# A change to a kernel

A Trainium2 kernel in raw Bass. Each change is traced through the code before it is run; then its result is given, and at the end why.

## The inputs

From the reference program:

~~~python
kernel_name = 'mk_gnn_ffn_d1_gnn_r8_648e0a'
~~~

The reference program's inputs, by name, type and shape:

~~~text
x: float32 [6250, 256]
src: int32 [106250]
dst: int32 [106250]
L0_gnn_Wq: float32 [256, 25]
L0_gnn_bq: float32 [25]
L0_gnn_Wk: float32 [256, 25]
L0_gnn_bk: float32 [25]
L0_ffn_gamma: float32 [256]
L0_ffn_beta: float32 [256]
L0_ffn_Wr: float32 [256, 8]
L0_ffn_br: float32 [8]
L0_ffn_W1: float32 [8, 256, 512]
L0_ffn_b1: float32 [8, 512]
L0_ffn_W2: float32 [8, 512, 256]
L0_ffn_b2: float32 [8, 256]
~~~

## The kernel

This version passes the check below. Parts that the changes do not touch are left out, as marked.

~~~python
import concourse.bass as bass
from concourse import mybir
from contextlib import ExitStack
F32 = mybir.dt.float32
BF16 = mybir.dt.bfloat16
I32 = mybir.dt.int32
I16 = mybir.dt.int16
U32 = mybir.dt.uint32
ALU = mybir.AluOpType
ACT = mybir.ActivationFunctionType
X_AXIS = mybir.AxisListType.X
AT_LEAST = "sem-ge"
P = 128
N = 6250
D = 256
S = 25
E_IN = 106250
NE = 8
H = 512
EPS = 1e-5
NT = -(-N // P)
LAST = N - (NT - 1) * P
CH = 7
NCH = NT // CH
CHROWS = CH * P
NULL_T = NT
NTX = NT + 1
PAD_DST = NT * P - 1
G = 4
GE = G * P
NG = -(-E_IN // GE)
GP = NG // 2
FULLP = E_IN // (2 * GE)
RESTE = E_IN - FULLP * 2 * GE
BAND = P // G
ROW = D + 1 + S
W1COLS = D + 1
XSLOTS = 8
ISLOTS = 8
AHEAD = 8
ICOLS = 80
ITEMS = P * ICOLS
TBITS = 64
BIG = 1e30
DK = 5.0
CAP = 6528
ST = 256
MROW = D + 4
XE_ROWS = NE * CAP
OUT_ROWS = N + ST
def build(nc, x, src, dst, Wq, bq, Wk, bk, gamma, beta, Wr, br, W1, b1, W2, b2, out):
    ctx = ExitStack()
    with ctx:
        def sb(name, shape, dt=F32):
            return ctx.enter_context(nc.sbuf_tensor(name, shape, dt))
        def sem(name):
            return ctx.enter_context(nc.semaphore(name))
        ctx.enter_context(nc.allow_non_contiguous_dma(reason="small columns of weights"))
        rows_dram = nc.dram_tensor("rows_dram", (NT * P, ROW), F32, kind="Internal").ap()
        item_dram = nc.dram_tensor("item_dram", (ITEMS,), I16, kind="Internal").ap()
        xe_dram = nc.dram_tensor("xe_dram", (XE_ROWS, MROW), F32, kind="Internal").ap()
# ... lines 62 to 65 left out
        dstcol = sb("dstcol", [P, NG, G])
        ident = sb("ident", [P, P])
        pen = sb("pen", [P, P], BF16)
# ... lines 69 to 75 left out
        vmask = sb("vmask", [P, 1])
        tail = sb("tail", [P, 2, MROW])
        wqk = sb("wqk", [P, 2, 2 * S])
        bqk = sb("bqk", [P, 2 * S])
        bkcol = sb("bkcol", [S, 1])
        wr = sb("wr", [P, 2, NE])
        brb = sb("brb", [P, NE])
        wrg = sb("wrg", [P, 2, NE])
        lbias = sb("lbias", [P, NE])
        betas = sb("betas", [P, 2, P])
        gcol = sb("gcol", [P, 2])
        bcol = sb("bcol", [P, 2])
        epsc = sb("epsc", [P, 2])
        arena_b = sb("arena_b", [P, 2 * NTX * P])
        kT = arena_b[:, 0:NTX * P]
        iota_n = arena_b[:, NTX * P:2 * NTX * P]
        w1s = arena_b[:, 0:2048].rearrange("p (e c h) -> p e c h", e=2, c=2)
        w2s = arena_b[:, 2048:4096].rearrange("p (e c d) -> p e c d", e=2, c=4)
        b2b = arena_b[:, 4096:6144].rearrange("p (e d) -> p e d", e=NE)
# ... lines 95 to 111 left out
        xlT = sb("xlT", [P, 2, 2, P])
# ... lines 113 to 129 left out
        ilist = sb("ilist", [ICOLS, P], I16)
        incl_i = sb("incl_i", [1, NG + 3], I32)
        idx = sb("idx", [P, ISLOTS, G], I32)
        kts = sb("kts", [S, P])
        qs = sb("qs", [P, G, BAND])
        qT = sb("qT", [BAND, G, P])
        mask = sb("mask", [P, 2, G, P], BF16)
        prob = sb("prob", [P, GE])
        probT = sb("probT", [P, GE])
        mx = sb("mx", [P, 1])
        mnew = sb("mnew", [P, 1])
        nbias = sb("nbias", [P, 2])
        mdiff = sb("mdiff", [P, 2])
        alpha = sb("alpha", [P, 2])
# ... lines 144 to 168 left out
        wtok = sb("wtok", [P, 2])
        tokB = sb("tokB", [P, 2], I32)
        b1e = sb("b1e", [P, 4])
        pb = [ctx.enter_context(nc.psum_tensor(f"pb{i}", [P, 512], F32)) for i in range(8)]
        score_bank = [pb[1], pb[4]]
        sums_bank = [pb[3], pb[5]]
        hidden_bank = [pb[1], pb[2], pb[5], pb[6]]
        s_cst = sem("s_cst"); s_zero = sem("s_zero"); s_wl = sem("s_wl"); s_x = sem("s_x")
        s_xf = [sem(f"s_xf{i}") for i in range(2)]; s_edge = sem("s_edge")
        s_id = sem("s_id"); s_iota = sem("s_iota"); s_grpd = sem("s_grpd"); s_gs = sem("s_gs")
# ... lines 179 to 181 left out
        s_st = sem("s_st"); s_mv = sem("s_mv"); s_ln = sem("s_ln"); s_rs = sem("s_rs"); s_xl = sem("s_xl")
        s_accw = sem("s_accw"); s_tp = sem("s_tp"); s_ev = sem("s_ev"); s_qk = sem("s_qk"); s_kt = sem("s_kt")
        s_qks = sem("s_qks"); s_q = sem("s_q"); s_m0 = sem("s_m0"); s_rw = sem("s_rw"); s_code = sem("s_code")
        s_it = sem("s_it")
        s_idx = [sem(f"s_idx{i}") for i in range(ISLOTS)]
        s_g = [sem(f"s_g{i}") for i in range(XSLOTS)]
        xg_free = sem("xg_free"); xg_ready = sem("xg_ready")
        s_qs = sem("s_qs"); s_qt = sem("s_qt"); s_qTs = sem("s_qTs"); s_kts = sem("s_kts"); s_mask = sem("s_mask")
        s_sc = sem("s_sc"); s_mx = sem("s_mx"); s_mn = sem("s_mn"); s_nb = sem("s_nb"); s_md = sem("s_md")
        s_ms = sem("s_ms"); s_p = sem("s_p"); s_al = sem("s_al"); s_pt = sem("s_pt"); s_pts = sem("s_pts")
        s_pv = sem("s_pv"); s_acc = sem("s_acc")
# ... lines 193 to 207 left out
        def col(ap, i, n=1):
            return ap[:, bass.ds(i, n)]
        item_words = item_row[:, :].bitcast(I32)
        def kept(eng, value, low, high):
            return eng.snap(eng.to_reg(value), donate=True, min_val=low, max_val=high)
        def item_reader(eng, k):
            words, known = {}, {}
            def field(j, shift, bits, high, scale=1):
                w = j // 2
                if w not in words:
                    words[w] = eng.value_load(item_words[0:1, bass.ds(k * 2 + w, 1)], min_val=0, max_val=2 ** 30 - 1)
                if (j, shift, bits) not in known:
                    value = (words[w] >> (16 * (j % 2) + shift)) & bits
                    known[j, shift, bits] = kept(eng, value * scale if scale > 1 else value, 0, high * scale)
                return known[j, shift, bits]
            return (lambda j: field(j, 0, TBITS - 1, NULL_T), lambda j: field(j, 6, 255, NG - 1),
                    lambda j: field(j, 6, XSLOTS - 1, XSLOTS - 1, scale=G))
        def quad_count(eng):
            return eng.value_load(incl_i[0:1, NG:NG + 1], min_val=NG // 4, max_val=NG * NT // 4)
        def last_quad(eng):
            return eng.value_load(incl_i[0:1, NG + 1:NG + 2], min_val=NG // 4 - 1, max_val=NG * NT // 4)
        def counter(eng, k):
            known = {}
            def number(j):
                if j not in known:
                    known[j] = 4 * k + j if isinstance(k, int) else eng.to_reg(k * 4 + j)
                return known[j]
            return number
        def expert_ends(eng, e):
            lo = eng.value_load(eend[0:1, bass.ds(e, 1)], min_val=0, max_val=NE * 25)
            hi = eng.value_load(eend[0:1, bass.ds(e + 1, 1)], min_val=1, max_val=NE * 25)
            return lo, hi
        def x_tiles(ap, lo, n):
            return ap[bass.ds(lo, n * P), :].rearrange("(t p) d -> p t d", p=P)
        @block.sync
        def _(sp):
# ... lines 244 to 269 left out
            def give_back(g, v):
                done = sp.value_load(incl_i[0:1, bass.ds(g, 1)], min_val=1, max_val=NG * NT)
                sp.wait_ge(s_pv, done)
                sp.sem_inc(xg_free, 1)
                sp.dma_start(idx[:, (v + AHEAD) % ISLOTS, :], srccol[:, bass.ds(g + AHEAD, 1), :].rearrange("p o g -> p (o g)"))\
                    .then_inc(s_idx[(v + AHEAD) % ISLOTS], 16)
            def load_x(c, b, last=False):
                if not last:
                    sp.dma_start(xr[:, b, :, :], x_tiles(x, c * CHROWS, CH)).then_inc(a_x[b], 16)
                else:
                    sp.dma_start(xr[:, b, 0:CH - 1, :], x_tiles(x, c * CHROWS, CH - 1)).then_inc(a_x[b], 16)
                    sp.dma_start(xr[0:LAST, b, CH - 1, :], x[(NT - 1) * P:N, :]).then_inc(a_x[b], 16)
# ... lines 282 to 285 left out
                for v in range(ISLOTS):
                    give_back(k * ISLOTS + v, v)
            n_items = kept(sp, quad_count(sp) * 4, NG, ITEMS)
            sp.wait_ge(s_acc, n_items + 1)
            sp.sem_inc(tk_s, 1)
            sp.wait_ge(s_qs, n_items + 3)
            sp.sem_inc(tk_s, 1)
            def store_x2(c, b, k, last=False):
                sp.wait_ge(a_x2, CH * (c + 1))
                if not last:
                    sp.dma_start(x_tiles(out, c * CHROWS, CH), xr[:, b, :, :]).then_inc(a_o[b], 16)
                else:
                    sp.dma_start(x_tiles(out, c * CHROWS, CH - 1), xr[:, b, 0:CH - 1, :]).then_inc(a_o[b], 16)
                    sp.dma_start(out[(NT - 1) * P:N, :], xr[0:LAST, b, CH - 1, :]).then_inc(a_o[b], 16)
# ... lines 300 to 348 left out
        def _(g):
            def cst(ins):
                ins.then_inc(s_cst, 1)
# ... lines 352 to 370 left out
            g.iota(itemidx[:, :], [[P, ICOLS]], base=0, channel_multiplier=1,
                   allow_small_or_imprecise_dtypes=True).then_inc(s_id, 1)
            g.iota(iota8[:, :], [[1, NE]], base=0, channel_multiplier=0,
                   allow_small_or_imprecise_dtypes=True).then_inc(s_id, 1)
            g.iota(ecap[:, :], [[CAP, NE]], base=0, channel_multiplier=0,
                   allow_small_or_imprecise_dtypes=True).then_inc(s_id, 1)
            g.iota(tok[:, :], [[P, NT]], base=0, channel_multiplier=1,
                   allow_small_or_imprecise_dtypes=True).then_inc(s_id, 1)
            g.memset(kT[:, NT * P:NTX * P], 0.0).then_inc(s_id, 1)
            g.memset(acc[:, NULL_T, :], 0.0).then_inc(s_id, 1)
            g.memset(m_all[:, NULL_T:NTX], 0.0).then_inc(s_id, 1)
            g.iota(iota_n, [[1, NTX * P]], base=0, channel_multiplier=0,
                   allow_small_or_imprecise_dtypes=True).then_inc(s_iota, 1)
            g.sem_inc(s_accw, 2)
            def keep(c, b):
                g.wait_ge(s_xl, CH * (c + 1))
                g.sem_inc(tk_g, 1)
                g.tensor_copy(acc[:, bass.ds(c * CH, CH), :], xlr[:, b, :, :]).then_inc(s_accw, 1)
# ... lines 389 to 416 left out
            def load_w(e, b):
                g.dma_start(w1s[:, b, :, :], W1[bass.ds(e, 1), :, :].rearrange("o (c p) h -> p (o c) h", p=P)).then_inc(b_w[b], 16)
                g.dma_start(w2s[:, b, :, :], W2[bass.ds(e, 1), :, :].rearrange("o (c p) d -> p (o c) d", p=P)).then_inc(b_w[b], 16)
            n_items = kept(g, quad_count(g) * 4, NG, ITEMS)
            g.wait_ge(s_acc, n_items + 1)
            g.sem_inc(tk_g, 1)
            load_w(0, 0)
            load_w(1, 1)
            def scatter(c, b, k, last=False):
                g.wait_ge(a_slot, c + 1)
                g.sem_inc(tk_g, 1)
                for u in range(CH):
                    n = LAST if last and u == CH - 1 else P
                    for r in range(2):
                        g.indirect_dma_start(
                            out=xe_dram[:, :], in_=rows[0:n, b, u, :], in_offset=None,
                            out_offset=bass.IndirectOffsetOnAxis(ap=slots[0:n, b, r, u:u + 1], axis=0))\
                            .then_inc(a_sc[b], 16)
# ... lines 435 to 442 left out
            def add_rows(e):
                lo, hi = expert_ends(g, e)
                with g.Fori(lo, hi) as i:
                    for k in range(2):
                        g.wait_ge(b_yb, i * 2 + k + 1)
                        g.sem_inc(tk_g, 1)
                        g.indirect_dma_start(
                            out=out[:, :], in_=ybuf[:, k, :], in_offset=None,
                            out_offset=bass.IndirectOffsetOnAxis(ap=tokB[:, k:k + 1], axis=0),
                            compute_op=ALU.add).then_inc(b_sc, 16)
                        g.wait_ge(b_sc, i * 32 + 16 * (k + 1))
                        g.sem_inc(b_t if k else tk_g, 1)
# ... lines 455 to 461 left out
        def _(v):
# ... lines 463 to 465 left out
            v.memset(qs[:, :, :], 0.0).then_inc(s_v0, 1)
            v.memset(xlr[:, :, :, D:W1COLS], 1.0).then_inc(s_v0, 1)
            v.memset(epsc[:, 0:1], EPS).then_inc(s_v0, 1)
            v.memset(epsc[:, 1:2], EPS * EPS).then_inc(s_v0, 1)
            v.memset(zero8[:, :], 0.0).then_inc(s_v0, 1)
            v.memset(asg[:, :, :], 0.0).then_inc(s_v0, 1)
            v.memset(eend[:, :], 0).then_inc(s_v0, 1)
            v.sem_inc(s_qks, 2)
            v.sem_inc(s_acc, 1)
            v.memset(stepw[:, :], 0.0).then_inc(s_v0, 1)
            v.memset(icode[:, :], 0.0).then_inc(s_v0, 1)
            v.wait_ge(s_edge, 64)
            for k in range(2):
                v.tensor_copy(rawf[0:GP, k, :], raw_i[0:GP, k, :]).then_inc(s_rawf, 1)
            v.wait_ge(s_rawf, 2)
            dg = rawf[0:GP, 1, :].rearrange("p (h n) -> p h n", h=2)
            v.tensor_reduce(gmin[0:GP, :], dg, axis=X_AXIS, op=ALU.min).then_inc(s_eng0, 1)
            v.tensor_reduce(gmax[0:GP, :], dg, axis=X_AXIS, op=ALU.max).then_inc(s_eng0, 1)
            v.wait_ge(s_eng0, 2)
            v.tensor_copy(ghl[0:GP, 0, :], gmax[0:GP, :]).then_inc(s_eng0, 1)
            v.tensor_copy(ghl[0:GP, 1, :], gmin[0:GP, :]).then_inc(s_eng0, 1)
            v.wait_ge(s_eng0, 4)
            v.tensor_scalar(ghl[0:GP, :, :], ghl[0:GP, :, :], 7, None, ALU.arith_shift_right).then_inc(s_eng0, 1)
            v.wait_ge(s_eng0, 5)
            v.tensor_copy(ghf[0:GP, 1, :], ghl[0:GP, 1, :]).then_inc(s_eng0, 1)
            v.tensor_tensor(ghf[0:GP, 0, :], ghl[0:GP, 0, :], ghl[0:GP, 1, :], ALU.subtract).then_inc(s_eng0, 1)
            v.wait_ge(s_eng0, 7)
            v.tensor_scalar(ghf[0:GP, 0, :], ghf[0:GP, 0, :], 1.0, None, ALU.add).then_inc(s_grp, 1)
            v.wait_ge(s_grp, 1)
            v.wait_ge(s_id, 13)
            for k in range(2):
                for h in range(2):
                    v.tensor_scalar(diag[0:GP, 2 * k + h, :], ident[0:GP, 0:GP], ghf[0:GP, k, h:h + 1], None, ALU.mult)\
                        .then_inc(s_grpd, 1)
            v.wait_ge(s_zero, 3)
            def node_tile(t):
                return acc[:, bass.ds(t, 1), 0:D].rearrange("p o d -> p (o d)")
            def statistics_0(c, b):
                for u in range(CH):
                    v.bn_stats(st[:, b, u, :], node_tile(c * CH + u)).then_inc(s_st, 1)
                v.wait_ge(s_st, CH * (c + 1))
                v.sem_inc(tk_v, 1)
                for u in range(CH):
                    v.bn_aggr(mv[:, b, u, :], st[:, b, u, :]).then_inc(s_mv, 1)
            def normalise_0(c, b):
                v.wait_ge(s_tp, CH * (c + 1))
                v.sem_inc(tk_v, 1)
                v.wait_ge(s_accw, c + 1)
                v.sem_inc(tk_v, 1)
                v.wait_ge(s_rs, c + 1)
                v.sem_inc(tk_v, 1)
                for u in range(CH):
                    v.tensor_scalar(xlr[:, b, u, 0:D], node_tile(c * CH + u), mv[:, b, u, 0:1], rstd[:, b, u:u + 1],
                                    ALU.subtract, ALU.mult).then_inc(s_xl, 1)
            def add_biases(c, b):
                made = CH * c + CH if isinstance(c, int) else v.to_reg(c * CH + CH)
                v.tensor_tensor(qk_all[:, bass.ds(c * CH, CH), :],
                                pb[2 + b][:, 0:CH * 2 * S].rearrange("p (u s) -> p u s", u=CH),
                                bqk[:, :].unsqueeze(1).to_broadcast([P, CH, 2 * S]), ALU.add)\
                    .wait_op(s_qk, made, AT_LEAST).then_inc(s_qks, 1)
# ... lines 526 to 532 left out
            for k in range(2):
                v.tensor_copy(cntb[:, k, :].rearrange("p (q h) -> p h q", h=2),
                              pb[3][:, k * 2 * GP:(k + 1) * 2 * GP].rearrange("p (h q) -> p h q", h=2)).then_inc(s_grpd, 1)
            v.wait_ge(s_wl, 16 * 9)
            with v.Fori(0, NCH // 2 - 1) as k:
                for b in range(2):
                    c = 2 * k + b
# ... lines 540 to 593 left out
            v.wait_ge(s_accw, 2 + NCH)
            v.wait_ge(s_kt, 2 + 2 * NCH)
            v.wait_ge(s_ir, 16)
            v.wait_ge(s_iota, 1)
            v.wait_ge(s_id, 13)
            v.tensor_reduce(m_all[:, 0:NT], prod[:, :, :], axis=X_AXIS, op=ALU.add).then_inc(s_m0, 1)
            v.wait_ge(s_m0, 1)
            def edge_mask(i, t, gr):
                v.tensor_tensor(mask[:, i % 2, :, :],
                                iota_n[:, bass.ds(t * P, P)].unsqueeze(1).to_broadcast([P, G, P]),
                                dstcol[:, bass.ds(gr, 1), :].rearrange("p o j -> p (o j)").unsqueeze(2).to_broadcast([P, G, P]),
                                ALU.not_equal).then_inc(s_mask, 1)
            def add_sums(i, t, done):
                a = acc[:, bass.ds(t, 1), :].rearrange("p o d -> p (o d)")
                v.scalar_tensor_tensor(out=a, in0=a, scalar=alpha[:, i % 2:i % 2 + 1], in1=sums_bank[i % 2][:, 0:W1COLS],
                                       op0=ALU.mult, op1=ALU.add).wait_op(s_pv, done, AT_LEAST).then_inc(s_acc, 1)
            def maximum(i, tile, done):
                v.wait_ge(s_sc, done)
                v.tensor_reduce(mx[:, :], score_bank[i % 2][:, :], axis=X_AXIS, op=ALU.max).then_inc(s_mx, 1)
                v.tensor_tensor(mnew[:, :], m_all[:, bass.ds(tile(i), 1)], mx[:, :], ALU.max)\
                    .wait_op(s_mx, done, AT_LEAST).then_inc(s_mn, 1)
                v.wait_ge(s_mn, done)
                v.tensor_scalar(nbias[:, i % 2:i % 2 + 1], mnew[:, :], -1.0 / DK, None, ALU.mult).then_inc(s_nb, 1)
            def keep_maximum(i, t, before, done):
                m = m_all[:, bass.ds(t, 1)]
                ins = v.tensor_tensor(mdiff[:, i % 2:i % 2 + 1], m, mnew[:, :], ALU.subtract)
                if before is not None:
                    ins.wait_op(s_al, before, AT_LEAST)
                ins.then_inc(s_md, 1)
                v.tensor_tensor(m, m, mnew[:, :], ALU.max).wait_op(s_md, done, AT_LEAST).then_inc(s_ms, 1)
            def quad(k):
                cnt = counter(v, k)
                tile, group, _ = item_reader(v, k)
                for i in range(4):
                    first = isinstance(k, int) and i == 0
                    edge_mask(i + 2, tile(i + 2), group(i + 2))
                    maximum(i + 1, tile, cnt(i + 2))
                    if not first:
                        add_sums(i - 1, tile(i - 1), cnt(i))
                    keep_maximum(i + 1, tile(i + 1), None if first else cnt(i), cnt(i + 2))
# ... lines 634 to 642 left out
            n_items = kept(v, n_quads * 4, NG, ITEMS)
            last_tile, all_sums = item_reader(v, last_quad(v))[0](3), v.to_reg(n_items)
            add_sums(3, last_tile, all_sums)
            v.wait_ge(s_acc, n_items + 1)
            v.sem_inc(tk_v, 1)
            def statistics(c, b, loaded):
                t0 = c * CH
                v.reciprocal(rl[:, :], acc[:, bass.ds(t0, CH), D:W1COLS].rearrange("p u o -> p (u o)")).then_inc(a_rl, 1)
                v.wait_ge(a_x[b], loaded)
                v.wait_ge(a_rl, c + 1)
                v.sem_inc(tk_v, 1)
                for u in range(CH):
                    v.scalar_tensor_tensor(out=xr[:, b, u, :], in0=acc[:, bass.ds(t0 + u, 1), 0:D].rearrange("p o d -> p (o d)"),
                                           scalar=rl[:, u:u + 1], in1=xr[:, b, u, :],
                                           op0=ALU.mult, op1=ALU.add).then_inc(a_x2, 1)
                for u in range(CH):
                    v.wait_ge(a_x2, CH * c + u + 1)
                    v.bn_stats(st[:, 0, u, :], xr[:, b, u, :]).then_inc(a_st, 1)
                v.wait_ge(a_st, CH * (c + 1))
                v.sem_inc(tk_v, 1)
                for u in range(CH):
                    v.bn_aggr(mv[:, 0, u, :], st[:, 0, u, :]).then_inc(a_mv, 1)
            def normalise(c, b, scattered):
                v.wait_ge(a_sc[b], scattered * 16 * 2 * CH)
                v.sem_inc(tk_v, 1)
                v.wait_ge(a_rs, c + 1)
                for u in range(CH):
                    v.tensor_scalar(rows[:, b, u, 0:D], xr[:, b, u, :], mv[:, 0, u, 0:1], rstd[:, 0, u:u + 1],
                                    ALU.subtract, ALU.mult).then_inc(a_xn, 1)
            STEPS = 17
            def route(c, b, last=False):
                n = [0]
                def step(ins):
                    ins.then_inc(a_v, 1)
                    n[0] += 1
                def steps():
                    return c * STEPS + n[0]
# ... lines 680 to 725 left out
                v.wait_ge(a_v, steps())
                v.tensor_copy(slots[:, b, :, :], slotf[:, :, :]).then_inc(a_slot, 1)
                assert n[0] == STEPS + last, n[0]
            v.wait_ge(s_id, 13)
            v.tensor_copy(ebase[:, :], ecap[:, :]).then_inc(a_cnt, 1)
            v.wait_ge(a_cnt, 1)
            for h in range(2):
                v.tensor_scalar(wrg[:, h, :], wr[:, h, :], gcol[:, h:h + 1], None, ALU.mult).then_inc(a_wr, 1)
                v.tensor_copy(betas[:, h, :], bcol[:, h:h + 1].to_broadcast([P, P])).then_inc(a_wr, 1)
            statistics(0, 0, 16)
            normalise(0, 0, 0)
# ... lines 737 to 766 left out
            def meta(ready):
                v.wait_ge(b_rl, ready)
                v.tensor_copy(metaA[:, :, :], xrows[:, :, D:MROW]).then_inc(b_meta, 1)
# ... lines 770 to 799 left out
        def _(a):
            a.preload_act_table_set("natural_log_exp_and_others")
            a.sem_inc(s_kt, 2)
            for o, i in ((wqk[:, :, 0:S], Wq.rearrange("(c p) s -> p c s", p=P)),
# ... lines 804 to 808 left out
                         (gcol[:, :], gamma.rearrange("(c p) -> p c", p=P)),
                         (bcol[:, :], beta.rearrange("(c p) -> p c", p=P))):
                a.dma_start(o, i).then_inc(s_wl, 16)
            a.dma_start(bkcol[:, :], bk.rearrange("(s o) -> s o", o=1)).then_inc(s_wl, 16)
            a.wait_ge(s_wl, 16 * 9)
            a.wait_ge(s_v0, 9)
            def inverse_std(c, b):
                a.wait_ge(s_mv, CH * (c + 1))
                nc.scalar.activation(lnv[:, b, :], mv[:, b, :, 1], ACT.Ln, bias=epsc[:, 0:1]).then_inc(s_ln, 1)
                a.wait_ge(s_ln, c + 1)
                nc.scalar.activation(rstd[:, b, :], lnv[:, b, :], ACT.Exp, scale=-0.5).then_inc(s_rs, 1)
            def copy_keys(c, lo, n, bank):
                a.wait_ge(s_qk, CH * c + lo + n)
                a.sem_inc(tk_a, 1)
                nc.scalar.activation(kT[0:S, bass.ds((c * CH + lo) * P, n * P)], bank[0:S, 0:n * P], ACT.Identity,
                                     bias=bkcol[:, :]).then_inc(s_kt, 1)
            def chunk_0(c, b, first=False, last=False):
                for u in range(CH):
                    a.wait_ge(s_tp, 2 * CH + c * CH + u + 1)
                    nc.scalar.copy(xlT[:, (7 * b + u) % 2, :, :].rearrange("p c n -> p (c n)"),
                                   pb[(7 * b + u) % 2][:, 0:D]).then_inc(s_ev, 1)
                    if u == 1 and not first:
                        copy_keys(c - 1, 4, CH - 4, pb[5])
                    if u == 1 and not last:
                        inverse_std(c + 1, 1 - b)
                    if u == CH - 2:
                        copy_keys(c, 0, 4, pb[4])
# ... lines 836 to 850 left out
            a.wait_ge(s_m0, 1)
            a.wait_ge(s_kt, 2 + 2 * NCH)
            def copy_k(t):
                nc.scalar.copy(kts[:, :], kT[0:S, bass.ds(t * P, P)]).then_inc(s_kts, 1)
            def copy_q(ready, slot):
                a.wait_ge(xg_ready, ready)
                a.sem_inc(tk_a, 1)
                nc.scalar.copy(qs[:, :, 0:S], xg[:, bass.ds(slot, G), W1COLS:ROW]).then_inc(s_qs, 1)
            def copy_qT(ahead):
                a.wait_ge(s_qt, ahead)
                for j in range(G):
                    nc.scalar.copy(qT[:, j, :], pb[0][j * BAND:(j + 1) * BAND, 0:P]).then_inc(s_qTs, 1)
            def exponentials(i, done):
                a.wait_ge(s_nb, done)
                nc.scalar.activation(prob[:, :], score_bank[i % 2][:, :], ACT.Exp, bias=nbias[:, i % 2:i % 2 + 1],
                                     scale=1.0 / DK).then_inc(s_p, 1)
            def scale_and_copy(i, done):
                a.wait_ge(s_md, done)
                nc.scalar.activation(alpha[:, i % 2:i % 2 + 1], mdiff[:, i % 2:i % 2 + 1], ACT.Exp, scale=1.0 / DK)\
                    .then_inc(s_al, 1)
                a.wait_ge(s_pt, done)
                nc.scalar.copy(probT[:, :], pb[2][:, :]).then_inc(s_pts, 1)
            def quad(k):
                cnt = counter(a, k)
                tile, group, slot = item_reader(a, k)
                for i in range(4):
                    ready, q_slot = a.to_reg(group(i + 3) + 1), slot(i + 3)
                    exponentials(i, cnt(i + 1))
                    copy_qT(cnt(i + 3))
                    copy_q(ready, q_slot)
                    copy_k(tile(i + 2))
                    scale_and_copy(i, cnt(i + 1))
# ... lines 883 to 891 left out
                quad(k)
            n_items = kept(a, n_quads * 4, NG, ITEMS)
            a.preload_act_table_set("natural_log_exp_and_others")
            a.wait_ge(s_acc, n_items + 1)
            a.sem_inc(tk_a, 1)
            def both_stds(c):
                a.wait_ge(a_mv, CH * (c + 1))
                nc.scalar.activation(lnv[:, 0, :], mv[:, 0, :, 1], ACT.Ln, bias=epsc[:, 1:2], scale=1.0 + EPS).then_inc(a_ln, 1)
                a.wait_ge(a_ln, c + 1)
                nc.scalar.activation(rstd[:, 0, :], lnv[:, 0, :], ACT.Exp, scale=-0.5).then_inc(a_rs, 1)
            def chunk_a(c, b, last=False):
                for u in range(CH):
                    w = (7 * b + u) % 2
                    a.wait_ge(a_tp, c * CH + u + 1)
                    nc.scalar.copy(xnT[:, w, :, :].rearrange("p c n -> p (c n)"), pb[4 + w][:, 0:D]).then_inc(a_ev, 1)
                if not last:
                    both_stds(c + 1)
                a.wait_ge(a_df, c + 1)
                nc.scalar.activation(ex[:, :], tdiff[:, :], ACT.Exp).then_inc(a_ex, 1)
# ... lines 911 to 918 left out
            def xT_copy(ready):
                a.wait_ge(b_xt, ready)
                for h in range(2):
                    nc.scalar.activation(xT[:, h, :], pb[0][:, h * ST:(h + 1) * ST], ACT.Identity,
                                         bias=bcol[:, h:h + 1], scale=gcol[:, h:h + 1]).then_inc(b_xe, 1)
            xT_copy(1)
            with a.Fori(0, NE) as e:
# ... lines 926 to 931 left out
                with a.Fori(lo, hi) as i:
                    rows_ready = [a.to_reg(i * 4 + m + 1) for m in range(4)]
                    ready = a.to_reg(i + 2)
                    for m in range(4):
                        a.wait_ge(b_h, rows_ready[m])
                        nc.scalar.activation(hT[:, m, :], hidden_bank[m][:, 0:ST], ACT.Gelu,
                                             bias=b1e[:, m:m + 1]).then_inc(b_g, 1)
                    xT_copy(ready)
        @block.tensor
        def _(pe):
            mm = nc.tensor.matmul
            pe.wait_ge(s_id, 13)
            pe.wait_ge(s_rawf, 2)
            pe.sem_inc(s_tp, 2 * CH)
            for h in range(2):
# ... lines 947 to 955 left out
                last = mm(pb[3][:, k * GP:(k + 1) * GP], ones[0:GP, :], diag[0:GP, k, :], start=True, stop=True,
                          skip_group_check=True)
            last.then_inc(s_grpb, 1)
            pe.wait_ge(s_wl, 16 * 9)
            def transposes_0(c, b, u):
                pe.wait_ge(s_xl, c * CH + u + 1)
                for h in range(2):
                    last = nc.tensor.transpose(pb[(7 * b + u) % 2][:, h * P:(h + 1) * P], xlr[:, b, u, h * P:(h + 1) * P],
                                               ident[:, :])
                last.then_inc(s_tp, 1)
            def products_0(c, b, u):
                w = (7 * b + u) % 2
                keys = pb[4][0:S, u * P:(u + 1) * P] if u < 4 else pb[5][0:S, (u - 4) * P:(u - 3) * P]
                pe.wait_ge(s_ev, c * CH + u + 1)
                for h in range(2):
                    mm(pb[2 + b][:, u * 2 * S:(u + 1) * 2 * S], xlT[:, w, h, :], wqk[:, h, :], start=h == 0, stop=h == 1,
                       skip_group_check=True)
                for h in range(2):
                    last = mm(keys, wqk[:, h, S:2 * S], xlT[:, w, h, :], start=h == 0, stop=h == 1, skip_group_check=True)
                last.then_inc(s_qk, 1)
            def chunk_0(c, b):
                transposes_0(c, b, 0)
                transposes_0(c, b, 1)
                pe.wait_ge(s_qks, c + 1)
                pe.sem_inc(tk_p, 1)
                pe.wait_ge(s_kt, c * 2 + 1)
                pe.sem_inc(tk_p, 1)
                for u in range(CH):
                    if u == 4:
                        pe.wait_ge(s_kt, c * 2 + 2)
                        pe.sem_inc(tk_p, 1)
                    products_0(c, b, u)
                    if u + 2 < CH:
                        transposes_0(c, b, u + 2)
# ... lines 990 to 993 left out
            pe.wait_ge(s_ec, 4)
            nc.tensor.transpose(pb[6][0:ICOLS, 0:P], icode[:, :], ident[:, :]).then_inc(s_it, 1)
            chunk_0(NCH - 1, 0)
            def q_transposes(ahead):
                pe.wait_ge(s_qs, ahead)
                nc.tensor.transpose(pb[0][:, 0:P], qs[:, :, :].rearrange("p j s -> p (j s)"), ident[:, :]).then_inc(s_qt, 1)
            def scores(i, done):
                pe.wait_ge(s_mask, done)
                for j in range(G):
                    mm(score_bank[i % 2][:, j * P:(j + 1) * P], mask[:, i % 2, j, :], pen[:, :], start=j == 0, stop=False)
                pe.wait_ge(s_kts, done)
                mm(score_bank[i % 2][:, :], kts[:, :], qT[0:S, :, :].rearrange("s j n -> s (j n)"), start=False, stop=True)\
                    .then_inc(s_sc, 1)
            def prob_transposes(done):
                pe.wait_ge(s_p, done)
                for j in range(G):
                    last = nc.tensor.transpose(pb[2][:, j * P:(j + 1) * P], prob[:, j * P:(j + 1) * P], ident[:, :])
                last.then_inc(s_pt, 1)
            def sums(i, slot, done):
                for j in range(G):
                    last = mm(sums_bank[i % 2][:, 0:W1COLS], probT[:, j * P:(j + 1) * P],
                              xg[:, bass.ds(slot + j, 1), 0:W1COLS].rearrange("p o d -> p (o d)"),
                              start=j == 0, stop=j == G - 1)
                    if j == 0:
                        last.wait_op(s_pts, done, AT_LEAST)
                last.then_inc(s_pv, 1)
            def quad(k):
                cnt = counter(pe, k)
                _, _, slot = item_reader(pe, k)
                for i in range(4):
                    first = isinstance(k, int) and i == 0
                    scores(i + 1, cnt(i + 2))
                    if not first:
                        before, made = slot(i - 1), cnt(i)
                    q_transposes(cnt(i + 3))
                    if not first:
                        sums(i - 1, before, made)
                    prob_transposes(cnt(i + 1))
            pe.wait_ge(s_m0, 1)
            n_quads = quad_count(pe)
            q_transposes(1)
# ... lines 1035 to 1038 left out
                quad(k)
            n_items = kept(pe, n_quads * 4, NG, ITEMS)
            last_slot, all_made = item_reader(pe, last_quad(pe))[2](3), pe.to_reg(n_items)
            sums(3, last_slot, all_made)
            pe.wait_ge(s_acc, n_items + 1)
            pe.sem_inc(tk_p, 1)
            pe.wait_ge(a_wr, 4)
            for h in range(2):
                last = mm(pb[3][:, 0:NE], betas[:, h, :], wr[:, h, :], start=h == 0, stop=h == 1)
            last.then_inc(a_lb, 1)
            def transposes_a(c, b, u):
                pe.wait_ge(a_xn, c * CH + u + 1)
                for h in range(2):
                    last = nc.tensor.transpose(pb[4 + (7 * b + u) % 2][:, h * P:(h + 1) * P],
                                               rows[:, b, u, h * P:(h + 1) * P], ident[:, :])
                last.then_inc(a_tp, 1)
            def logits(c, b, u):
                pe.wait_ge(a_ev, c * CH + u + 1)
                for h in range(2):
                    last = mm(pb[6][:, 64 * b + u * NE:64 * b + (u + 1) * NE], xnT[:, (7 * b + u) % 2, h, :], wrg[:, h, :],
                              start=h == 0, stop=h == 1, skip_group_check=True)
                last.then_inc(a_lg, 1)
# ... lines 1061 to 1079 left out
            def x_transposes(loaded, taken=None):
                pe.wait_ge(b_rl, loaded)
                for k in range(2):
                    for h in range(2):
                        if k == 1 and h == 0 and taken is not None:
                            pe.wait_ge(b_ys, taken)
                        last = nc.tensor.transpose(pb[0][:, h * ST + k * P:h * ST + (k + 1) * P],
                                                   xrows[:, k, h * P:(h + 1) * P], ident[:, :])
                last.then_inc(b_xt, 1)
# ... lines 1089 to 1114 left out
_INS = ['x', 'src', 'dst', 'L0_gnn_Wq', 'L0_gnn_bq', 'L0_gnn_Wk', 'L0_gnn_bk', 'L0_ffn_gamma', 'L0_ffn_beta',
        'L0_ffn_Wr', 'L0_ffn_br', 'L0_ffn_W1', 'L0_ffn_b1', 'L0_ffn_W2', 'L0_ffn_b2']
def kernel(**inputs):
# ... lines 1118 to 1123 left out
    for name in _INS:
        a = _np.ascontiguousarray(inputs[name])
        arrays[f"in_{name}_dram"] = a
        args.append(nc.dram_tensor(f"in_{name}_dram", a.shape, _mybir.dt.from_np(a.dtype), kind="ExternalInput").ap())
    args.append(nc.dram_tensor("out_0_dram", (OUT_ROWS, D), _mybir.dt.float32, kind="ExternalOutput").ap())
# ... lines 1129 to 1132 left out
~~~

## The check

Each version is built for the chip and then run in the instruction-level simulator with its race detector on. The run must end, and the outputs must be finite and agree with the reference within bounds. A version can fail by a data race, a semaphore race, a deadlock, NaN or inf, wrong values, a read of memory that it has not written, or a refusal by the build. The simulator fills memory that was never written with NaN and refuses most reads of bytes that still belong to an earlier tile. The race detector takes semaphore waits and drains, with what follows from them, as order. Queue order serves between TensorE's matmuls and transposes, except in the row-tile case below; on another engine it does not order a compute instruction's write after an earlier compute instruction's read, whatever the distance. It also counts as data races, when nothing orders them, two engines on one PSUM bank and 32-partition quadrant, reads included; two matmuls from different row tiles of one tiling mode into one bank and quadrant; and two Pool instructions in which different Q7 cores both read or both write the same 16 partitions, the cores being counted from each operand's start partition. A wait on an engine's compute instruction covers its earlier compute instructions. Most reads of SBUF or PSUM bytes last written under another tensor's name are refused, padding included.

## Change 1, to the kernel above

~~~diff
--- before.py
+++ after.py
@@ -9,6 +9,7 @@
 ALU = mybir.AluOpType
 ACT = mybir.ActivationFunctionType
 X_AXIS = mybir.AxisListType.X
+XY_AXIS = mybir.AxisListType.XY
 AT_LEAST = "sem-ge"
 P = 128
 N = 6250
@@ -76,8 +77,9 @@
         vmask = sb("vmask", [P, 1])
         tail = sb("tail", [P, 2, MROW])
         wqk = sb("wqk", [P, 2, 2 * S])
+        wk4 = sb("wk4", [P, 2, G, BAND])
         bqk = sb("bqk", [P, 2 * S])
-        bkcol = sb("bkcol", [S, 1])
+        bkcol = sb("bkcol", [P, 1])
         wr = sb("wr", [P, 2, NE])
         brb = sb("brb", [P, NE])
         wrg = sb("wrg", [P, 2, NE])
@@ -86,9 +88,10 @@
         gcol = sb("gcol", [P, 2])
         bcol = sb("bcol", [P, 2])
         epsc = sb("epsc", [P, 2])
-        arena_b = sb("arena_b", [P, 2 * NTX * P])
+        arena_b = sb("arena_b", [P, 9816])
         kT = arena_b[:, 0:NTX * P]
-        iota_n = arena_b[:, NTX * P:2 * NTX * P]
+        iota_p = sb("iota_p", [P, P])
+        first_node = sb("first_node", [P, NTX])
         w1s = arena_b[:, 0:2048].rearrange("p (e c h) -> p e c h", e=2, c=2)
         w2s = arena_b[:, 2048:4096].rearrange("p (e c d) -> p e c d", e=2, c=4)
         b2b = arena_b[:, 4096:6144].rearrange("p (e d) -> p e d", e=NE)
@@ -130,12 +133,12 @@
         ilist = sb("ilist", [ICOLS, P], I16)
         incl_i = sb("incl_i", [1, NG + 3], I32)
         idx = sb("idx", [P, ISLOTS, G], I32)
-        kts = sb("kts", [S, P])
+        kts = sb("kts", [P, P])
         qs = sb("qs", [P, G, BAND])
-        qT = sb("qT", [BAND, G, P])
+        qT = sb("qT", [P, P])
         mask = sb("mask", [P, 2, G, P], BF16)
         prob = sb("prob", [P, GE])
-        probT = sb("probT", [P, GE])
+        probT = sb("probT", [P, 2, GE])
         mx = sb("mx", [P, 1])
         mnew = sb("mnew", [P, 1])
         nbias = sb("nbias", [P, 2])
@@ -169,9 +172,10 @@
         wtok = sb("wtok", [P, 2])
         tokB = sb("tokB", [P, 2], I32)
         b1e = sb("b1e", [P, 4])
-        pb = [ctx.enter_context(nc.psum_tensor(f"pb{i}", [P, 512], F32)) for i in range(8)]
-        score_bank = [pb[1], pb[4]]
-        sums_bank = [pb[3], pb[5]]
+        ps = ctx.enter_context(nc.psum_tensor("pb", [P, 8 * 512], F32))
+        pb = [ps[:, i * 512:(i + 1) * 512] for i in range(8)]
+        score_banks = ps[:, 4 * 512:8 * 512].rearrange("p (j n) -> p j n", j=G)[:, :, 0:P]
+        sums_bank = [pb[3], pb[1]]
         hidden_bank = [pb[1], pb[2], pb[5], pb[6]]
         s_cst = sem("s_cst"); s_zero = sem("s_zero"); s_wl = sem("s_wl"); s_x = sem("s_x")
         s_xf = [sem(f"s_xf{i}") for i in range(2)]; s_edge = sem("s_edge")
@@ -182,7 +186,7 @@
         s_st = sem("s_st"); s_mv = sem("s_mv"); s_ln = sem("s_ln"); s_rs = sem("s_rs"); s_xl = sem("s_xl")
         s_accw = sem("s_accw"); s_tp = sem("s_tp"); s_ev = sem("s_ev"); s_qk = sem("s_qk"); s_kt = sem("s_kt")
         s_qks = sem("s_qks"); s_q = sem("s_q"); s_m0 = sem("s_m0"); s_rw = sem("s_rw"); s_code = sem("s_code")
-        s_it = sem("s_it")
+        s_it = sem("s_it"); s_wz = sem("s_wz")
         s_idx = [sem(f"s_idx{i}") for i in range(ISLOTS)]
         s_g = [sem(f"s_g{i}") for i in range(XSLOTS)]
         xg_free = sem("xg_free"); xg_ready = sem("xg_ready")
@@ -286,7 +290,7 @@
                 for v in range(ISLOTS):
                     give_back(k * ISLOTS + v, v)
             n_items = kept(sp, quad_count(sp) * 4, NG, ITEMS)
-            sp.wait_ge(s_acc, n_items + 1)
+            sp.wait_ge(s_acc, n_items + 2)
             sp.sem_inc(tk_s, 1)
             sp.wait_ge(s_qs, n_items + 3)
             sp.sem_inc(tk_s, 1)
@@ -376,10 +380,11 @@
                    allow_small_or_imprecise_dtypes=True).then_inc(s_id, 1)
             g.iota(tok[:, :], [[P, NT]], base=0, channel_multiplier=1,
                    allow_small_or_imprecise_dtypes=True).then_inc(s_id, 1)
-            g.memset(kT[:, NT * P:NTX * P], 0.0).then_inc(s_id, 1)
             g.memset(acc[:, NULL_T, :], 0.0).then_inc(s_id, 1)
             g.memset(m_all[:, NULL_T:NTX], 0.0).then_inc(s_id, 1)
-            g.iota(iota_n, [[1, NTX * P]], base=0, channel_multiplier=0,
+            g.iota(iota_p[:, :], [[1, P]], base=0, channel_multiplier=0,
+                   allow_small_or_imprecise_dtypes=True).then_inc(s_iota, 1)
+            g.iota(first_node[:, :], [[P, NTX]], base=0, channel_multiplier=0,
                    allow_small_or_imprecise_dtypes=True).then_inc(s_iota, 1)
             g.sem_inc(s_accw, 2)
             def keep(c, b):
@@ -418,7 +423,7 @@
                 g.dma_start(w1s[:, b, :, :], W1[bass.ds(e, 1), :, :].rearrange("o (c p) h -> p (o c) h", p=P)).then_inc(b_w[b], 16)
                 g.dma_start(w2s[:, b, :, :], W2[bass.ds(e, 1), :, :].rearrange("o (c p) d -> p (o c) d", p=P)).then_inc(b_w[b], 16)
             n_items = kept(g, quad_count(g) * 4, NG, ITEMS)
-            g.wait_ge(s_acc, n_items + 1)
+            g.wait_ge(s_acc, n_items + 2)
             g.sem_inc(tk_g, 1)
             load_w(0, 0)
             load_w(1, 1)
@@ -471,9 +476,12 @@
             v.memset(asg[:, :, :], 0.0).then_inc(s_v0, 1)
             v.memset(eend[:, :], 0).then_inc(s_v0, 1)
             v.sem_inc(s_qks, 2)
-            v.sem_inc(s_acc, 1)
+            v.sem_inc(s_acc, 2)
             v.memset(stepw[:, :], 0.0).then_inc(s_v0, 1)
             v.memset(icode[:, :], 0.0).then_inc(s_v0, 1)
+            v.memset(wk4[:, :, :, :], 0.0).then_inc(s_wz, 1)
+            v.memset(bkcol[:, :], 0.0).then_inc(s_wz, 1)
+            v.memset(kT[:, NT * P:NTX * P], 0.0).then_inc(s_wz, 1)
             v.wait_ge(s_edge, 64)
             for k in range(2):
                 v.tensor_copy(rawf[0:GP, k, :], raw_i[0:GP, k, :]).then_inc(s_rawf, 1)
@@ -492,7 +500,7 @@
             v.wait_ge(s_eng0, 7)
             v.tensor_scalar(ghf[0:GP, 0, :], ghf[0:GP, 0, :], 1.0, None, ALU.add).then_inc(s_grp, 1)
             v.wait_ge(s_grp, 1)
-            v.wait_ge(s_id, 13)
+            v.wait_ge(s_id, 12)
             for k in range(2):
                 for h in range(2):
                     v.tensor_scalar(diag[0:GP, 2 * k + h, :], ident[0:GP, 0:GP], ghf[0:GP, k, h:h + 1], None, ALU.mult)\
@@ -533,7 +541,7 @@
             for k in range(2):
                 v.tensor_copy(cntb[:, k, :].rearrange("p (q h) -> p h q", h=2),
                               pb[3][:, k * 2 * GP:(k + 1) * 2 * GP].rearrange("p (h q) -> p h q", h=2)).then_inc(s_grpd, 1)
-            v.wait_ge(s_wl, 16 * 9)
+            v.wait_ge(s_wl, 16 * 16)
             with v.Fori(0, NCH // 2 - 1) as k:
                 for b in range(2):
                     c = 2 * k + b
@@ -594,22 +602,23 @@
             v.wait_ge(s_accw, 2 + NCH)
             v.wait_ge(s_kt, 2 + 2 * NCH)
             v.wait_ge(s_ir, 16)
-            v.wait_ge(s_iota, 1)
-            v.wait_ge(s_id, 13)
+            v.wait_ge(s_iota, 2)
+            v.wait_ge(s_id, 12)
             v.tensor_reduce(m_all[:, 0:NT], prod[:, :, :], axis=X_AXIS, op=ALU.add).then_inc(s_m0, 1)
             v.wait_ge(s_m0, 1)
             def edge_mask(i, t, gr):
-                v.tensor_tensor(mask[:, i % 2, :, :],
-                                iota_n[:, bass.ds(t * P, P)].unsqueeze(1).to_broadcast([P, G, P]),
-                                dstcol[:, bass.ds(gr, 1), :].rearrange("p o j -> p (o j)").unsqueeze(2).to_broadcast([P, G, P]),
-                                ALU.not_equal).then_inc(s_mask, 1)
+                v.scalar_tensor_tensor(
+                    out=mask[:, i % 2, :, :], in0=iota_p[:, :].unsqueeze(1).to_broadcast([P, G, P]),
+                    scalar=first_node[:, bass.ds(t, 1)],
+                    in1=dstcol[:, bass.ds(gr, 1), :].rearrange("p o j -> p (o j)").unsqueeze(2).to_broadcast([P, G, P]),
+                    op0=ALU.add, op1=ALU.not_equal).then_inc(s_mask, 1)
             def add_sums(i, t, done):
                 a = acc[:, bass.ds(t, 1), :].rearrange("p o d -> p (o d)")
                 v.scalar_tensor_tensor(out=a, in0=a, scalar=alpha[:, i % 2:i % 2 + 1], in1=sums_bank[i % 2][:, 0:W1COLS],
                                        op0=ALU.mult, op1=ALU.add).wait_op(s_pv, done, AT_LEAST).then_inc(s_acc, 1)
             def maximum(i, tile, done):
                 v.wait_ge(s_sc, done)
-                v.tensor_reduce(mx[:, :], score_bank[i % 2][:, :], axis=X_AXIS, op=ALU.max).then_inc(s_mx, 1)
+                v.tensor_reduce(mx[:, :], score_banks[:, :, :], axis=XY_AXIS, op=ALU.max).then_inc(s_mx, 1)
                 v.tensor_tensor(mnew[:, :], m_all[:, bass.ds(tile(i), 1)], mx[:, :], ALU.max)\
                     .wait_op(s_mx, done, AT_LEAST).then_inc(s_mn, 1)
                 v.wait_ge(s_mn, done)
@@ -643,7 +652,7 @@
             n_items = kept(v, n_quads * 4, NG, ITEMS)
             last_tile, all_sums = item_reader(v, last_quad(v))[0](3), v.to_reg(n_items)
             add_sums(3, last_tile, all_sums)
-            v.wait_ge(s_acc, n_items + 1)
+            v.wait_ge(s_acc, n_items + 2)
             v.sem_inc(tk_v, 1)
             def statistics(c, b, loaded):
                 t0 = c * CH
@@ -726,7 +735,7 @@
                 v.wait_ge(a_v, steps())
                 v.tensor_copy(slots[:, b, :, :], slotf[:, :, :]).then_inc(a_slot, 1)
                 assert n[0] == STEPS + last, n[0]
-            v.wait_ge(s_id, 13)
+            v.wait_ge(s_id, 12)
             v.tensor_copy(ebase[:, :], ecap[:, :]).then_inc(a_cnt, 1)
             v.wait_ge(a_cnt, 1)
             for h in range(2):
@@ -809,8 +818,11 @@
                          (gcol[:, :], gamma.rearrange("(c p) -> p c", p=P)),
                          (bcol[:, :], beta.rearrange("(c p) -> p c", p=P))):
                 a.dma_start(o, i).then_inc(s_wl, 16)
-            a.dma_start(bkcol[:, :], bk.rearrange("(s o) -> s o", o=1)).then_inc(s_wl, 16)
-            a.wait_ge(s_wl, 16 * 9)
+            a.wait_ge(s_wz, 3)
+            for j in range(G):
+                a.dma_start(wk4[:, :, j, 0:S], Wk.rearrange("(c p) s -> p c s", p=P)).then_inc(s_wl, 16)
+                a.dma_start(bkcol[j * BAND:j * BAND + S, :], bk.rearrange("(s o) -> s o", o=1)).then_inc(s_wl, 16)
+            a.wait_ge(s_wl, 16 * 16)
             a.wait_ge(s_v0, 9)
             def inverse_std(c, b):
                 a.wait_ge(s_mv, CH * (c + 1))
@@ -820,7 +832,7 @@
             def copy_keys(c, lo, n, bank):
                 a.wait_ge(s_qk, CH * c + lo + n)
                 a.sem_inc(tk_a, 1)
-                nc.scalar.activation(kT[0:S, bass.ds((c * CH + lo) * P, n * P)], bank[0:S, 0:n * P], ACT.Identity,
+                nc.scalar.activation(kT[:, bass.ds((c * CH + lo) * P, n * P)], bank[:, 0:n * P], ACT.Identity,
                                      bias=bkcol[:, :]).then_inc(s_kt, 1)
             def chunk_0(c, b, first=False, last=False):
                 for u in range(CH):
@@ -851,25 +863,25 @@
             a.wait_ge(s_m0, 1)
             a.wait_ge(s_kt, 2 + 2 * NCH)
             def copy_k(t):
-                nc.scalar.copy(kts[:, :], kT[0:S, bass.ds(t * P, P)]).then_inc(s_kts, 1)
+                nc.scalar.copy(kts[:, :], kT[:, bass.ds(t * P, P)]).then_inc(s_kts, 1)
             def copy_q(ready, slot):
                 a.wait_ge(xg_ready, ready)
                 a.sem_inc(tk_a, 1)
                 nc.scalar.copy(qs[:, :, 0:S], xg[:, bass.ds(slot, G), W1COLS:ROW]).then_inc(s_qs, 1)
             def copy_qT(ahead):
                 a.wait_ge(s_qt, ahead)
-                for j in range(G):
-                    nc.scalar.copy(qT[:, j, :], pb[0][j * BAND:(j + 1) * BAND, 0:P]).then_inc(s_qTs, 1)
+                nc.scalar.copy(qT[:, :], pb[0][:, 0:P]).then_inc(s_qTs, 1)
             def exponentials(i, done):
                 a.wait_ge(s_nb, done)
-                nc.scalar.activation(prob[:, :], score_bank[i % 2][:, :], ACT.Exp, bias=nbias[:, i % 2:i % 2 + 1],
+                nc.scalar.activation(prob[:, :].rearrange("p (j n) -> p j n", j=G),
+                                     score_banks[:, :, :], ACT.Exp, bias=nbias[:, i % 2:i % 2 + 1],
                                      scale=1.0 / DK).then_inc(s_p, 1)
             def scale_and_copy(i, done):
                 a.wait_ge(s_md, done)
                 nc.scalar.activation(alpha[:, i % 2:i % 2 + 1], mdiff[:, i % 2:i % 2 + 1], ACT.Exp, scale=1.0 / DK)\
                     .then_inc(s_al, 1)
                 a.wait_ge(s_pt, done)
-                nc.scalar.copy(probT[:, :], pb[2][:, :]).then_inc(s_pts, 1)
+                nc.scalar.copy(probT[:, i % 2, :], pb[2][:, :]).then_inc(s_pts, 1)
             def quad(k):
                 cnt = counter(a, k)
                 tile, group, slot = item_reader(a, k)
@@ -892,7 +904,7 @@
                 quad(k)
             n_items = kept(a, n_quads * 4, NG, ITEMS)
             a.preload_act_table_set("natural_log_exp_and_others")
-            a.wait_ge(s_acc, n_items + 1)
+            a.wait_ge(s_acc, n_items + 2)
             a.sem_inc(tk_a, 1)
             def both_stds(c):
                 a.wait_ge(a_mv, CH * (c + 1))
@@ -940,7 +952,7 @@
         @block.tensor
         def _(pe):
             mm = nc.tensor.matmul
-            pe.wait_ge(s_id, 13)
+            pe.wait_ge(s_id, 12)
             pe.wait_ge(s_rawf, 2)
             pe.sem_inc(s_tp, 2 * CH)
             for h in range(2):
@@ -956,7 +968,7 @@
                 last = mm(pb[3][:, k * GP:(k + 1) * GP], ones[0:GP, :], diag[0:GP, k, :], start=True, stop=True,
                           skip_group_check=True)
             last.then_inc(s_grpb, 1)
-            pe.wait_ge(s_wl, 16 * 9)
+            pe.wait_ge(s_wl, 16 * 16)
             def transposes_0(c, b, u):
                 pe.wait_ge(s_xl, c * CH + u + 1)
                 for h in range(2):
@@ -965,13 +977,14 @@
                 last.then_inc(s_tp, 1)
             def products_0(c, b, u):
                 w = (7 * b + u) % 2
-                keys = pb[4][0:S, u * P:(u + 1) * P] if u < 4 else pb[5][0:S, (u - 4) * P:(u - 3) * P]
+                keys = pb[4][:, u * P:(u + 1) * P] if u < 4 else pb[5][:, (u - 4) * P:(u - 3) * P]
                 pe.wait_ge(s_ev, c * CH + u + 1)
                 for h in range(2):
                     mm(pb[2 + b][:, u * 2 * S:(u + 1) * 2 * S], xlT[:, w, h, :], wqk[:, h, :], start=h == 0, stop=h == 1,
                        skip_group_check=True)
                 for h in range(2):
-                    last = mm(keys, wqk[:, h, S:2 * S], xlT[:, w, h, :], start=h == 0, stop=h == 1, skip_group_check=True)
+                    last = mm(keys, wk4[:, h, :, :].rearrange("p j s -> p (j s)"), xlT[:, w, h, :], start=h == 0, stop=h == 1,
+                              skip_group_check=True)
                 last.then_inc(s_qk, 1)
             def chunk_0(c, b):
                 transposes_0(c, b, 0)
@@ -997,21 +1010,28 @@
             def q_transposes(ahead):
                 pe.wait_ge(s_qs, ahead)
                 nc.tensor.transpose(pb[0][:, 0:P], qs[:, :, :].rearrange("p j s -> p (j s)"), ident[:, :]).then_inc(s_qt, 1)
-            def scores(i, done):
+            def scores(i, done, taken=None):
                 pe.wait_ge(s_mask, done)
+                if taken is not None:
+                    pe.wait_ge(s_p, taken)
                 for j in range(G):
-                    mm(score_bank[i % 2][:, j * P:(j + 1) * P], mask[:, i % 2, j, :], pen[:, :], start=j == 0, stop=False)
+                    mm(score_banks[:, j, :], mask[:, i % 2, j, :], pen[:, :], start=True, stop=False)
                 pe.wait_ge(s_kts, done)
-                mm(score_bank[i % 2][:, :], kts[:, :], qT[0:S, :, :].rearrange("s j n -> s (j n)"), start=False, stop=True)\
-                    .then_inc(s_sc, 1)
+                pe.wait_ge(s_qTs, done)
+                for j in range(G):
+                    band = slice(j * BAND, j * BAND + S)
+                    last = mm(score_banks[:, j, :], kts[band, :], qT[band, :], start=False, stop=True)
+                last.then_inc(s_sc, 1)
             def prob_transposes(done):
                 pe.wait_ge(s_p, done)
                 for j in range(G):
                     last = nc.tensor.transpose(pb[2][:, j * P:(j + 1) * P], prob[:, j * P:(j + 1) * P], ident[:, :])
                 last.then_inc(s_pt, 1)
-            def sums(i, slot, done):
+            def sums(i, slot, done, added):
+                if added is not None:
+                    pe.wait_ge(s_acc, added)
                 for j in range(G):
-                    last = mm(sums_bank[i % 2][:, 0:W1COLS], probT[:, j * P:(j + 1) * P],
+                    last = mm(sums_bank[i % 2][:, 0:W1COLS], probT[:, i % 2, j * P:(j + 1) * P],
                               xg[:, bass.ds(slot + j, 1), 0:W1COLS].rearrange("p o d -> p (o d)"),
                               start=j == 0, stop=j == G - 1)
                     if j == 0:
@@ -1022,13 +1042,13 @@
                 _, _, slot = item_reader(pe, k)
                 for i in range(4):
                     first = isinstance(k, int) and i == 0
-                    scores(i + 1, cnt(i + 2))
+                    scores(i + 1, cnt(i + 2), cnt(i + 1))
                     if not first:
                         before, made = slot(i - 1), cnt(i)
                     q_transposes(cnt(i + 3))
+                    prob_transposes(cnt(i + 1))
                     if not first:
-                        sums(i - 1, before, made)
-                    prob_transposes(cnt(i + 1))
+                        sums(i - 1, before, made, None if first or (isinstance(k, int) and i < 2) else cnt(i))
             pe.wait_ge(s_m0, 1)
             n_quads = quad_count(pe)
             q_transposes(1)
@@ -1039,8 +1059,8 @@
                 quad(k)
             n_items = kept(pe, n_quads * 4, NG, ITEMS)
             last_slot, all_made = item_reader(pe, last_quad(pe))[2](3), pe.to_reg(n_items)
-            sums(3, last_slot, all_made)
-            pe.wait_ge(s_acc, n_items + 1)
+            sums(3, last_slot, all_made, pe.to_reg(n_items))
+            pe.wait_ge(s_acc, n_items + 2)
             pe.sem_inc(tk_p, 1)
             pe.wait_ge(a_wr, 4)
             for h in range(2):
~~~

### Trace

1. The diff in order.
- `XY_AXIS` is added. `wk4` [P,2,4,32] is new and `bkcol` grows to [P,1].
- `arena_b` goes from 12800 to 9816 columns. `iota_n` gives way to `iota_p` [P,128] and `first_node` [P,50].
- `kts` and `qT` become [P,P]; `probT` gets two halves.
- One PSUM tensor `ps` is cut into `pb[0..7]`. Scores use columns 0:128 of banks 4-7, single-buffered; sums use banks 3 and 1.
- `s_wz` is new. `s_acc` starts at 2, with final waits at `n_items + 2`. `s_id` goes from 13 to 12, `s_iota` from 1 to 2, `s_wl` from 9 to 16 DMAs.
- The kT null memset moves from Pool to Vector; two iotas replace one.
- `edge_mask` becomes `scalar_tensor_tensor`; the maximum reduces XY.
- Keys are made on 128 partitions; `copy_qT` is one copy.
- `scores` gets an `s_p` wait, an `s_qTs` wait and four row-band matmuls. `sums` gets an `s_acc` wait and follows `prob_transposes`.

2. Space. The arena loses 2984*4 = 11936 bytes and `qT` loses 1536. `wk4` adds 1024, `iota_p` 512, `first_node` 200 and `probT` 2048. The total shrinks. kT ends at 50*128 = 6400 and the printed views at 6144, both under 9816. Arena views on the omitted lines 95 to 111 cannot be judged.

3. Setup counts. Nine DMAs were counted before, one being `bkcol`. Eight remain and the loop adds 2*4, so 16*16 = 256 is exact. Could a DMA land before the zeroing memset? `a.wait_ge(s_wz, 3)` stands before the loop and all three increments are Vector memsets, issued before Vector's `s_edge` wait. The order holds, and no printed Vector wait before them needs ACT. Pool loses exactly one `s_id` increment, and the printed waits at 13 all became 12. Pool's two iotas give `s_iota` 2, which Vector awaits before `edge_mask`.

4. Keys. `wk4[:, h, :, :]` is [128,128] and yields key s on partition 32j+s, with zeros on pad rows; `bkcol` is zero there too. PE reads it after `s_wl` 256. `copy_keys` now covers all four quadrants of banks 4 and 5. Does that collide with PE? In chunk c PE waits for `s_kt` 2c+1 before bank 4 and 2c+2 before bank 5. `s_kt` starts at 2, so these are exactly the two copies of chunk c-1. The null tile kT[:, 6272:6400] is written by Vector, and ACT has passed `s_wz` 3.

5. Mask. iota_p[n] + first_node[t] = n + 128t, at most 6399, exact in fp32, then compared with dst: the old value. Both SBUF tensor inputs start at partition 0, so no quadrant mismatch arises. The scalar is [P,1] fp32 at a register offset; the Trainium skill allows a pointer scalar read per partition but does not say whether its offset may come from a register. Nothing printed shows a refusal.

6. Row bands. Band j is partitions 32j to 32j+24, starting at 0, 32, 64, 96, legal tile positions. Do two row tiles meet in one bank? Output j lies in bank 4+j alone, so no. The mask matmul before it uses all 128 rows, hence another tiling mode, and overlaps every row group; the original tile-0 score matmul also followed such a matmul into its bank. Its `start=True` clears that bank's written bits, it writes columns 0:128, and the band matmul adds to them. The four groups are in separate zero regions. `tensor_reduce` and Exp read [P,4,128] across four banks, all written; the Trainium skill's advanced-details page allows one instruction to read several PSUM banks.

7. Single-buffered scores. Take item numbers from 0. At trip i, `scores(i+1)` waits `s_p >= i+1`, which is `exponentials(i)`, the last reader of score i; `maximum(i)` precedes it through `s_nb`. For i=0 the value is 1, for item 41 it is 41. `maximum(i+1)` then waits `s_sc >= i+2`, incremented by the last band. Matmuls complete in program order by the Trainium skill's TensorE page, so it covers the other three bands.

8. `qT` and `kts`. `copy_qT` now increments once per item. `scores(i+1)` waits `s_qTs >= i+2`, supplied by the copy for item i+1 in ACT trip i-1. Scores for items 0 and 1 rely on the omitted ACT prologue. Could `copy_qT(i+2)` overwrite `qT` early? It waits `s_qt >= i+3`, whose transpose follows `scores(i+1)` on PE. `q_transposes` overwrites bank 0 only after `scores(i+1)` has waited `s_kts >= i+2`, which lies behind the previous `copy_qT` on ACT.

9. Swapped order. `prob_transposes(i)` now writes bank 2 before `sums(i-1)` has waited `s_pts`. Can ACT still be copying bank 2 for item i-1? The wait is `s_p >= i+1`; Exp i comes after `scale_and_copy(i-1)` on ACT and a wait on a compute instruction covers earlier compute instructions of that engine. Ordered. For probT, `scale_and_copy(i)` writes half i%2, last read by `sums(i-2)` in PE trip i-1. ACT waits `s_pt >= i+1`, from PE trip i, so that read is past.

10. Sums banks. After `add_sums(n)`, `s_acc` is n+3. `sums(i-1)` reuses the bank of item i-3 and waits `cnt(i)` = i, which is n+3 with n = i-3. First trips: i=0 skips, i=1 has no wait, i=2 waits 2 (already set), i=3 waits 3, so `add_sums(0)`. A later quad k=10, i=0: `sums(39)` waits 40, `add_sums(37)`. Last: item L = n_items-1 waits n_items, `add_sums(L-2)`. Exact in all cases.

11. Deadlock check. PE trip i needs Exp i, which needs `maximum(i)` from Vector trip i-1 and `scores(i)` from PE trip i-1. ACT before Exp i needs `prob_transposes(i-1)`, also PE trip i-1. `sums(i-1)` needs `add_sums(i-3)` from Vector trip i-2. Vector's `add_sums(i-1)` in trip i needs `sums(i-1)`, which awaits nothing later. Gather refills depend on groups summed several items earlier. Every edge points backwards.

12. Phase borders. Entry: Vector's waits for `s_kt` and `s_ir` precede `s_m0`, which PE awaits, so banks 4 and 5 are read out. Exit: `n_items + 2` is met only by the last `add_sums`, behind the extra `maximum` on Vector and, through `s_pv` and `s_pts`, behind `copy_k`. So `load_w` cannot overwrite kT early, and PE's later use of banks 3 to 6 is clear.

13. Weighing. Nothing printed fails. Remaining risks are omitted waits on `s_id`, `s_wl` or `s_acc`, the register-offset pointer scalar, and the arena's omitted views. The riskiest new access is `prob_transposes(i)` writing bank 2 ahead of `sums(i-1)`, closed by `pe.wait_ge(s_p, done)`. The forecast is a pass.

Verdict before the run: it passes the check (chance of passing: 83 in 100).

### Result

The version passed the check. It also gave the right result on a Trainium2 chip.

## Why change 1 passed

A near version failed with a data race:

~~~text
RaceCondition: Single-core race (core 0)
READ(alpha) without proper synchronization with prior op WRITE(alpha) which is Activation instruction #1641, but this READ is only synchronized with Activation instructions through #1640.
Prior Instruction I-3875 : ACT Activation wait:S[s_md]>=R[Activation_tmp_3749] out=[dt.float32@alpha_set+1:[[2, 128], [1, 1]]] in=[dt.float32@mdiff_set+1:[[2, 128], [1, 1]], 0, 0.2, 0] func=ActivationFunctionType.Exp  update:S[s_al]++1
[cut]
~~~

From that version to this one:

~~~diff
--- before.py
+++ after.py
@@ -878,9 +878,9 @@
                                      scale=1.0 / DK).then_inc(s_p, 1)
             def scale_and_copy(i, done):
-                a.wait_ge(s_pt, done)
-                nc.scalar.copy(probT[:, i % 2, :], pb[2][:, :]).then_inc(s_pts, 1)
                 a.wait_ge(s_md, done)
                 nc.scalar.activation(alpha[:, i % 2:i % 2 + 1], mdiff[:, i % 2:i % 2 + 1], ACT.Exp, scale=1.0 / DK)\
                     .then_inc(s_al, 1)
+                a.wait_ge(s_pt, done)
+                nc.scalar.copy(probT[:, i % 2, :], pb[2][:, :]).then_inc(s_pts, 1)
             def quad(k):
                 cnt = counter(a, k)
~~~

The place most easily broken is `alpha`, written on ACT and read on Vector by `add_sums`, which waits only on `s_pv`. Vector's `s_al` wait for an item's alpha, in `keep_maximum`, is issued only after that item's `add_sums`, and none is printed for the last item. Inside the loop PE's `s_p` wait on the next item's Exp also covers alpha, but before the last `add_sums` PE waits on no later Exp. There the order must come through a chain: alpha's Exp, then the `probT` copy with `s_pts`, then `last.wait_op(s_pts, done, AT_LEAST)` in `sums`, then `s_pv`, then `add_sums`.

In this version `scale_and_copy` issues alpha's Exp first and the `probT` copy second. By the check's text, a wait on an engine's compute instruction covers its earlier compute instructions, so `s_pts` carries alpha with it.

The near version put the copy first. Its message says the READ of `alpha` is synchronized only through Activation instruction #1640, while the write is #1641: the wait reached the instruction just before the write, which by the diff is likely that item's copy. The deciding rule comes from the check's text, and the message applies it.

The other new risk, single-buffered scores, is held by `pe.wait_ge(s_p, taken)`, and the two sums banks by `pe.wait_ge(s_acc, added)`. Versions without those lines: not run.

The trace in hindsight. The forecast was right. Steps 7, 9 and 10 close the buffer reuse that the change introduces: scores, `probT` and the sums banks. The chain that carries `alpha` to `add_sums` was not tested; step 12 cites `s_pts` only for `copy_k`.



Steps 2, 8 and 13 lean on left-out lines: arena views, the ACT prologue and hidden waits. The pass settles these for the simulator, and the correct result on the chip agrees. The register-offset pointer scalar of step 5 was accepted by the build.

To carry over. Where a reader waits on a semaphore that another value's producer raises, check that the value it reads is issued earlier on that producing engine, especially when two instructions in one helper such as `scale_and_copy` could be swapped.
